# A change to a kernel

A Trainium2 kernel in raw Bass. Each change is traced through the code before it is run; then its result is given, and at the end why.

## The inputs

From the reference program:

~~~python
kernel_name = 'mk_early_fusion_d1_tok_img512_r4_0fade8'
~~~

The reference program's inputs, by name, type and shape:

~~~text
x: float32 [64, 3, 224, 224]
txt: float32 [64, 77, 128]
L0_tok_conv_w: float32 [768, 128]
L0_tok_conv_b: float32 [128]
L0_tok_cls_token: float32 [1, 1, 128]
L0_tok_pos_embed: float32 [1, 197, 128]
L0_tok_ln1_w: float32 [4, 128]
L0_tok_ln1_b: float32 [4, 128]
L0_tok_qkv_w: float32 [4, 128, 384]
L0_tok_qkv_b: float32 [4, 384]
L0_tok_proj_w: float32 [4, 128, 128]
L0_tok_proj_b: float32 [4, 128]
L0_tok_ln2_w: float32 [4, 128]
L0_tok_ln2_b: float32 [4, 128]
L0_tok_fc1_w: float32 [4, 128, 256]
L0_tok_fc1_b: float32 [4, 256]
L0_tok_fc2_w: float32 [4, 256, 128]
L0_tok_fc2_b: float32 [4, 128]
L0_tok_norm_w: float32 [128]
L0_tok_norm_b: float32 [128]
L0_attn_q_w: float32 [128, 128]
L0_attn_kv_w: float32 [256, 128]
L0_ffn_ln_g: float32 [128]
L0_ffn_ln_b: float32 [128]
L0_ffn_w_r: float32 [8, 128]
L0_ffn_b_r: float32 [8]
L0_ffn_W1: float32 [8, 128, 512]
L0_ffn_b1: float32 [8, 512]
L0_ffn_W2: float32 [8, 512, 128]
L0_ffn_b2: float32 [8, 128]
~~~

## The kernel

This version passes the check below. Parts that the changes do not touch are left out, as marked.

~~~python
from contextlib import ExitStack
import concourse.bass as bass
from concourse import mybir
F32 = mybir.dt.float32
BF16 = mybir.dt.bfloat16
F16 = mybir.dt.float16
ALU = mybir.AluOpType
ACT = mybir.ActivationFunctionType
AX = mybir.AxisListType
P = 128
BATCH = 64
HALF = BATCH // 2
DEPTH = 4
DIM = 128
# ... lines 15 to 22 left out
TXT = 77
EXPERTS = 8
EHID = 512
EPS = 1e-5
RT = 99
NVIT = 2 * RT
NALL = TXT + NVIT
ROWS = (TXT, RT, RT)
# ... lines 31 to 35 left out
PART = 64
NPAD = 276
VBIAS = 9
SLOTS = 4
G_EXP = 19
G_ALL = G_EXP + 6
LEAD = 2
# ... lines 43 to 50 left out
class Step:
    def __init__(self, i, u):
        if u >= SLOTS:
            i, u = i + 1, u - SLOTS
        elif u < 0:
# ... lines 56 to 59 left out
        self.sample = i * (SLOTS // 2) + (u // 2 + HALF * (u % 2))
    def at(self, d):
        return Step(self.i, self.u + d)
def job_order(spread):
    order = []
    for m in range(LEAD):
        order += [(name, m) for name in ("T", "Q", "K", "V", *spread)]
    order.append(("M", 0))
    for n in range(BATCH):
        if n + LEAD < BATCH:
            order.append(("T", n + LEAD))
        if n:
            order.append(("E0", n - 1))
        if n + LEAD < BATCH:
            order += [("Q", n + LEAD), ("K", n + LEAD), ("V", n + LEAD)]
        if n:
            order += [("E1", n - 1), ("E2", n - 1)]
        if n + LEAD < BATCH:
            order += [(name, n + LEAD) for name in spread]
        if n + 1 < BATCH:
            order.append(("M", n + 1))
    return order + [("E0", BATCH - 1), ("E1", BATCH - 1), ("E2", BATCH - 1)]
INNER = 5
def bank_of(T, name, s):
    if s.k is not None:
        at = T.jobs[(name, s.k)]
        return at % 2, at // 2
    k = INNER + (s.u - INNER) % SLOTS + SLOTS
    at = T.jobs[(name, k)]
    return at % 2, s.n * (T.per_step // 2) + (at // 2 - k * T.per_step // 2)
class Attention:
    def __init__(self, cross, sem):
        tag = "x_" if cross else "a_"
        self.cross = cross
        self.tiles = ([(0, TXT, TXT, 0), (1, RT, RT, TXT), (2, RT, RT - 1, TXT + RT)] if cross
                      else [(1, RT, RT, 0), (2, RT, RT - 1, RT)])
        self.nq = NALL if cross else NVIT
        self.nk = self.nq - 1
        self.hpu = 1 if cross else 2
        self.upt = HEADS // self.hpu
        self.units = len(self.tiles) * self.upt
        self.slots = [[] for _ in range(8)] + [[2 * w, 2 * w + 1] for w in range(8)] + [[16 + w] for w in range(8)]
        self.even_slots = [[w] for w in range(self.units)]
        if cross:
            self.even_slots, x = [], 0
            for w in range(self.units):
                count = 0 if w < 4 else 2 if w in (10, 12, 14, 16) else 1
                self.even_slots.append(list(range(x, x + count)))
                x += count
        self.cpj = 1 if cross else 2
# ... lines 110 to 120 stand in the diff
        self.hi_ready = sem(tag + "hi_ready")
        self.lo_ready = sem(tag + "lo_ready")
        self.plain_ready = sem(tag + "plain_ready")
# ... lines 124 to 128 left out
        self.link = sem(tag + "link")
        self.bias_added = sem(tag + "bias_added")
    def plain_at(self, s, w):
        return (self.slots if self.cross and s.u % 2 else self.even_slots)[w]
    def kv(self, s):
        return s.at(1 if s.u % 2 == 0 else -1) if self.cross else s
    def last_kv(self, s):
        return s.at(1) if self.cross and s.u % 2 == 0 else s
def fusion_kernel(nc, d, out):
    with ExitStack() as ctx:
        def sb(name, shape, dt=F32):
            return ctx.enter_context(nc.sbuf_tensor(name, shape, dt))
# ... lines 141 to 187 left out
        probs = sb("probs", [P, 4, 2 * NVIT])
        oT = sb("oT", [P, 2, NALL])
        rec = sb("rec", [P, 2, HEADS])
# ... lines 191 to 198 stand in the diff
        rr = sb("rr", [P, BATCH * 3])
        s1 = sb("s1", [P, BATCH * 3])
        s2 = sb("s2", [P, BATCH * 3])
# ... lines 202 to 224 left out
        plain = [ctx.enter_context(nc.psum_tensor(f"plain{i}", [P, 512], F32)) for i in range(2)]
        score = [ctx.enter_context(nc.psum_tensor(f"score{i}", [P, 512], F32)) for i in range(2)]
        outp = [ctx.enter_context(nc.psum_tensor(f"outp{i}", [P, 512], F32)) for i in range(2)]
# ... lines 228 to 234 left out
        emb_link = sem("emb_link")
# ... lines 236 to 250 left out
        m_link = sem("m_link")
        n_xn = sem("n_xn")
        n_w = sem("n_w")
        n_h = sem("n_h")
        n_link = sem("n_link")
# ... lines 256 to 288 left out
        passed_v = sem("passed_v")
# ... lines 290 to 292 left out
        def h_tile(b, t, rows=None):
            return h[0:ROWS[t] if rows is None else rows, bass.ds(b * (3 * DIM) + t * DIM, DIM)]
# ... lines 295 to 305 left out
        def _(sp):
# ... lines 307 to 309 left out
            with nc.allow_non_contiguous_dma(reason="small rows of constants"):
# ... lines 311 to 323 left out
                for t in range(2):
                    const(norm_rows[0:RT, t, :], d["norm"][t].partition_broadcast(RT))
# ... lines 326 to 330 left out
            sp.dma_start(h[0:TXT, :].rearrange("p (b t n) -> p b t n", b=BATCH, t=3)[:, :, 0, :],
                         d["txt"].rearrange("b p n -> p b n")).then_inc(txt_in, 16)
            def load_image(b, slot):
                img = imgs[slot].rearrange("p (g w) -> p g w", g=GRID)
                for half in range(2):
                    for c in range(3):
                        lo = half * SHIFT + c * PATCH
                        sp.dma_start(img[lo:lo + PATCH, :, 0:IMG - half * PIX],
                                     d["x"][bass.ds(b * 3 + c, 1), :, :, half * PIX:IMG]
                                     .rearrange("o p g w -> (o p) g w")).then_inc(img_in[slot], 16)
            for b in range(2):
                load_image(b, b)
            with sp.Fori(1, HALF) as i:
# ... lines 344 to 346 left out
            def load_attention(l):
                sp.dma_start(wqkv[:, :], d["qkv_w"][bass.ds(l, 1)].rearrange("o k n -> (o k) n")).then_inc(wa_in, 16)
                sp.dma_start(wproj[:, :], d["proj_w"][bass.ds(l, 1)].rearrange("o k n -> (o k) n")).then_inc(wa_in, 16)
                sp.dma_start(vec_a[:, :], d["vec"][bass.ds(l, 1), :, 0:5].rearrange("o k n -> (o k) n")).then_inc(wa_in, 16)
                sp.dma_start(row_a[0:RT, :], d["rows"][bass.ds(l * 2, 1), :].broadcast_to([RT, DIM])).then_inc(wa_in, 16)
            def load_mlp(l):
                sp.dma_start(wfc1[:, :], d["fc1_w"][bass.ds(l, 1)].rearrange("o k n -> (o k) n")).then_inc(wm_in, 16)
                sp.dma_start(wfc2[:, :, :], d["fc2_w"][bass.ds(l, 1)].rearrange("o (c k) n -> (o k) c n", c=2)).then_inc(wm_in, 16)
                sp.dma_start(vec_m[:, :], d["vec"][bass.ds(l, 1), :, 5:VBIAS].rearrange("o k n -> (o k) n")).then_inc(wm_in, 16)
                sp.dma_start(row_m[0:RT, :], d["rows"][bass.ds(l * 2 + 1, 1), :].broadcast_to([RT, DIM])).then_inc(wm_in, 16)
            with nc.allow_non_contiguous_dma(reason="small rows of constants"):
                load_attention(0)
                load_mlp(0)
                with sp.Fori(1, DEPTH) as l:
                    sp.wait_ge(A.link, l * (A.tail * BATCH))
                    load_attention(l)
                    sp.wait_ge(m_link, l * (4 * BATCH))
                    load_mlp(l)
            sp.wait_ge(X.link, X.tail * BATCH)
# ... lines 366 to 371 left out
            with sp.Fori(0, BATCH) as b:
                sp.wait_ge(e_h, b + 1)
                for t, lo, rows in ((0, NTOK, TXT), (1, 0, RT), (2, RT, RT - 1)):
                    sp.dma_start(out[bass.ds(b, 1), lo:lo + rows, :].rearrange("o p n -> (o p) n"),
                                 h_tile(b, t, rows)).then_inc(out_done, 16)
            sp.wait_ge(out_done, 16 * 3 * BATCH)
        @block.tensor
        def _(pe):
# ... lines 380 to 387 left out
                    mm = pe.matmul(misc[u][:, 0:NPATCH], wconv[0:SHIFT + CROWS, q, :],
                                   img[0:SHIFT + CROWS, :, :, q], start=(q == 0), stop=(q == PIX - 1))
                mm.then_inc(conv_done, 1)
# ... lines 391 to 397 stand in the diff
                mm.then_inc(emb_done, 1)
            conv(0, 0, True)
            conv(1, 1, True)
            embed(0, 0, True)
            embed(1, 1, True)
            with pe.Fori(1, HALF) as i:
# ... lines 404 to 407 left out
            def project(T, s, base, names, wq, wk, wv):
                y = yT[:, s.u % 2, :]
                for name in names:
                    bank, at = bank_of(T, name, s)
                    pe.wait_ge(T.job_taken[bank], base * T.phase_jobs + (at + 1))
                    if name == "T":
                        pe.wait_ge(T.xn_ready, base * BATCH + s.n + 1)
                        for t, (_, rows, _, col) in enumerate(T.tiles):
                            mm = pe.transpose(misc[bank][:, col:col + rows], xn[0:rows, s.u % 2, t, :],
                                              ident[0:rows, 0:rows])
                    elif name == "V":
                        for t, (_, rows, _, col) in enumerate(T.tiles):
                            mm = pe.matmul(misc[bank][0:rows, t * DIM:(t + 1) * DIM], y[:, col:col + rows], wv,
                                           start=True, stop=True)
                    else:
                        if name == "Q":
                            tbank, tat = bank_of(T, "T", s)
                            pe.wait_ge(T.job_taken[tbank], base * T.phase_jobs + (tat + 2))
# ... lines 426 to 428 left out
            def spread(T, s, base, name):
                bank, at = bank_of(T, name, s)
                pe.wait_ge(T.job_taken[bank], base * T.phase_jobs + (at + 1))
                pe.wait_ge(T.lo_ready, base * BATCH + s.n + 1)
                side = "qk".index(name[0])
                for j in range(T.cpj):
                    for part in range(2):
                        mm = pe.matmul(misc[bank][:, j * T.nq:(j + 1) * T.nq],
                                       parts[:, side, part, int(name[1]) * T.cpj + j, :],
                                       hilo[:, s.u % 2, part, side, 0:T.nq], start=(part == 0), stop=(part == 1))
                mm.then_inc(T.job_done[bank], 1)
            def spread_taken(T, s, base, names):
                for name in names:
                    bank, at = bank_of(T, name, s if name[0] == "q" else T.last_kv(s))
                    pe.wait_ge(T.job_taken[bank], base * T.phase_jobs + (at + 2))
            def plain_unit(T, s, base, w):
# ... lines 445 to 448 left out
                _, rows, _, col = T.tiles[w // T.upt]
# ... lines 450 to 454 left out
            def max_job(T, s, base):
                bank, at = bank_of(T, "M", s)
                pe.wait_ge(T.job_taken[bank], base * T.phase_jobs + (at + 1))
                pe.wait_ge(T.max_taken, (base * BATCH + s.n + 1) * T.units)
                low = misc[bank][:, :].bitcast(BF16)
                for t, (_, rows, _, col) in enumerate(T.tiles):
# ... lines 461 to 463 left out
            def score_unit(T, s, base, w):
                if w == 0:
                    spread_taken(T, s, base, [side + str(PAIRS // T.cpj - 1) for side in "kq"])
                    bank, at = bank_of(T, "M", s)
                    pe.wait_ge(T.job_taken[bank], base * T.phase_jobs + (at + 2))
# ... lines 469 to 478 left out
            def value_unit(T, s, base, w):
                if w == 0:
                    bank, at = bank_of(T, "V", T.kv(s))
                    pe.wait_ge(T.job_taken[bank], base * T.phase_jobs + (at + 2))
# ... lines 483 to 493 left out
            def back(T, s, base, tiles, name):
                bank, at = bank_of(T, name, s)
                pe.wait_ge(T.job_taken[bank], base * T.phase_jobs + (at + 1))
# ... lines 497 to 503 left out
            def end_job(T, s, base, j):
# ... lines 505 to 512 left out
                pe.wait_ge(T.job_taken[bank], base * T.phase_jobs + (at + 1))
                pbank, pat = bank_of(T, f"E{j - 1}", s)
                pe.wait_ge(T.job_taken[pbank], base * T.phase_jobs + (pat + 2))
# ... lines 516 to 523 left out
            def attention(T, base, w_all):
                wq, wk, wv = (w_all[:, k * DIM:(k + 1) * DIM] for k in range(3))
                for m in range(LEAD):
                    project(T, Step(0, m), base, "TQKV", wq, wk, wv)
                    for name in T.spread:
                        spread(T, Step(0, m), base, name)
# ... lines 530 to 532 left out
                def step(s):
                    ahead = s.k is None or s.k + LEAD < BATCH
                    more = s.k is None or s.k + 1 < BATCH
                    for w in range(T.units):
                        if w == 1 and s.k != 0:
                            end_job(T, s.at(-1), base, 0)
                        if w == 2 and ahead:
                            project(T, s.at(LEAD), base, "QKV", wq, wk, wv)
# ... lines 541 to 544 left out
                        if ahead:
                            for name in T.spread_at.get(w, ()):
                                spread(T, s.at(LEAD), base, name)
                        if w == 0 and ahead and T.cross:
                            project(T, s.at(LEAD), base, "T", wq, wk, wv)
                        score_unit(T, s, base, w)
                        if w == 0 and ahead and not T.cross:
                            project(T, s.at(LEAD), base, "T", wq, wk, wv)
# ... lines 553 to 563 left out
                with pe.Fori(1, BATCH // SLOTS - 1) as i:
# ... lines 565 to 570 left out
            def mlp(l):
# ... lines 572 to 585 left out
                    for c in range(2):
                        mm = pe.matmul(plain[u][:, c * NVIT:(c + 1) * NVIT], wfc1[:, c * P:(c + 1) * P],
                                       yT[:, u, 0:NVIT], start=True, stop=True)
                    mm.then_inc(m_f1, 1)
# ... lines 590 to 596 stand in the diff
                                           wfc2[:, c, :], start=(c == 0), stop=(c == 1))
                    mm.then_inc(m_f2, 1)
                turn(0, 0)
                turn(1, 1)
# ... lines 601 to 605 left out
                with pe.Fori(1, HALF - 1) as i:
# ... lines 607 to 613 left out
            with pe.Fori(0, DEPTH) as l:
# ... lines 615 to 622 left out
            def turn_all(bank, slot, done):
                for t, (_, rows, _, col) in enumerate(X.tiles):
                    mm = pe.transpose(misc[bank][:, col:col + rows], xn[0:rows, slot, t, :], ident[0:rows, 0:rows])
# ... lines 626 to 631 left out
            def router(n, u, first=False):
# ... lines 633 to 635 left out
                for t, (_, rows, _, col) in enumerate(X.tiles):
# ... lines 637 to 644 left out
            with pe.Fori(1, HALF - 1) as i:
# ... lines 646 to 657 left out
            def turn_gates(n):
                pe.wait_ge(e_gn, n + 1)
                pe.wait_ge(e_y, n + 1)
                for t, (_, rows, _, col) in enumerate(X.tiles):
# ... lines 662 to 726 left out
        def _(act):
# ... lines 728 to 736 left out
            def take(T, s, base, name):
                bank, at = bank_of(T, name, s)
                act.wait_ge(T.job_done[bank], base * T.phase_jobs + (at + 1))
                return misc[bank], T.job_taken[bank]
            def take_turned(T, s, base):
                ps, taken = take(T, s, base, "T")
                y = yT[:, s.u % 2, 0:T.nq]
                if T.cross:
                    act.activation(y, ps[:, 0:T.nq], ACT.Copy).then_inc(taken, 1)
                else:
                    act.activation(y, ps[:, 0:T.nq], ACT.Identity, bias=vec_a[:, 1:2],
                                   scale=vec_a[:, 0:1]).then_inc(taken, 1)
            def take_projection(T, s, base, used):
                if used:
                    act.wait_ge(T.lo_ready, base * BATCH + s.n - 1)
                for k, name in enumerate("QK"):
                    ps, taken = take(T, s, base, name)
                    dst = qk[:, s.u % 2, k, 0:T.nq]
                    if T.cross:
                        ins = act.activation(dst, ps[:, 0:T.nq], ACT.Copy, scale=1.0 if k else float(DIM) ** -0.5)
                    elif k:
                        ins = act.activation(dst, ps[:, 0:T.nq], ACT.Identity, bias=vec_a[:, 3:4])
                    else:
                        ins = act.activation(dst, ps[:, 0:T.nq], ACT.Identity, bias=qbias[:, :],
                                             scale=float(HD) ** -0.5)
                    ins.then_inc(taken, 1)
            def take_spread(T, s, base, name):
                ps, taken = take(T, s, base, name)
                c = int(name[1]) * T.cpj
                if name[0] == "q":
                    block = ps[:, 0:T.cpj * T.nq].rearrange("p (c n) -> p c n", c=T.cpj)
                    for half in range(2):
                        h0 = 2 * c + half
                        ins = act.activation(qst[half * PART:(half + 1) * PART, s.u, h0:h0 + 2 * T.cpj - 1:2, 0:T.nq],
                                             block[half * PART:(half + 1) * PART, :, :], ACT.Copy)
                    ins.then_inc(taken, 1)
                    return
                act.activation(kst[:, s.u, c:c + T.cpj, 0:T.nq],
                               ps[:, 0:T.cpj * T.nq].rearrange("p (c n) -> p c n", c=T.cpj),
                               ACT.Copy).then_inc(taken, 1)
            def take_value(T, s, base):
                ps, taken = take(T, s, base, "V")
# ... lines 779 to 783 left out
                act.activation(vaug[0:RT, s.u, first:first + 2, :, 0:HD], v[0:RT, first:first + 2],
                               ACT.Copy).then_inc(taken, 1)
            def take_max(T, s, base):
                ps, taken = take(T, s, base, "M")
# ... lines 788 to 792 left out
                act.activation(mT[:, s.u % 2, col:col + 2 * RT].rearrange("p (t n) -> p t n", t=2),
                               low[:, first * P:(first + 2) * P].rearrange("p (t n) -> p t n", t=2)[:, :, 0:RT],
                               ACT.Copy).then_inc(taken, 1)
            def take_output(T, s, base):
                act.wait_ge(T.pv_done, (base * BATCH + (s.n + 1)) * T.units)
                for c in range(2):
                    ins = act.activation(oT[:, c, 0:T.nq], outp[c][:, 0:T.nq], ACT.Copy)
                ins.then_inc(T.out_ready, 1)
            def exp_unit(T, s, base, w):
# ... lines 802 to 804 left out
                rows = T.tiles[w // T.upt][2]
                act.activation(probs[0:rows, w % 4, 0:T.hpu * T.nq], score[w % 2][0:rows, 0:T.hpu * T.nq],
                               ACT.Exp).then_inc(T.exp_ready, 1)
            def attention(T, base):
                for m in range(LEAD):
# ... lines 810 to 812 left out
                    for name in T.act_takes:
                        take_spread(T, Step(0, m), base, name)
                take_max(T, Step(0, 0), base)
                def step(s):
                    ahead = s.k is None or s.k + LEAD < BATCH
                    for w in range(T.units):
                        if w == 2 and ahead:
                            take_projection(T, s.at(LEAD), base, True)
                            take_value(T, s.at(LEAD), base)
                        if w == 3 and s.k != 0 and not T.cross:
                            take_heads(T, s.at(-1), base)
                        if ahead:
                            for name in T.spread_at.get(w, ()):
                                if name in T.act_takes:
                                    take_spread(T, s.at(LEAD), base, name)
                        if w == 0 and ahead and T.cross:
                            take_turned(T, s.at(LEAD), base)
                        exp_unit(T, s, base, w)
                        if w == 0 and ahead and not T.cross:
                            take_turned(T, s.at(LEAD), base)
# ... lines 833 to 835 left out
                def take_heads(T, s, base):
                    ps, taken = take(T, s, base, "E1")
                    act.activation(onT[:, :], ps[:, 0:NVIT], ACT.Copy).then_inc(taken, 1)
                for u in range(SLOTS):
                    step(Step(0, u))
                with act.Fori(1, BATCH // SLOTS - 1) as i:
# ... lines 842 to 845 left out
                if not T.cross:
                    take_heads(T, Step(BATCH // SLOTS - 1, SLOTS - 1), base)
            def mlp(l):
                def norm(n, u):
                    act.wait_ge(m_t, l * BATCH + n + 1)
                    act.activation(yT[:, u, 0:NVIT], misc[u][:, 0:NVIT], ACT.Identity, bias=vec_m[:, 1:2],
                                   scale=vec_m[:, 0:1]).then_inc(m_y, 1)
                def gelu(n, u):
                    act.wait_ge(m_f1, l * BATCH + n + 1)
                    for c in range(2):
                        ins = act.activation(gT[:, u, c, :], plain[u][:, c * NVIT:(c + 1) * NVIT], ACT.Gelu,
                                             bias=vec_m[:, 2 + c:3 + c])
                    ins.then_inc(m_g, 1)
                norm(0, 0)
                norm(1, 1)
                gelu(0, 0)
                with act.Fori(0, HALF - 1) as i:
                    for u in range(2):
# ... lines 864 to 870 stand in the diff
                attention(A, l)
                act.wait_ge(A.link, l * (A.tail * BATCH) + A.tail * BATCH)
                deviation(variances)
                act.wait_ge(wm_in, l * (16 * WM) + 16 * WM)
                mlp(l)
                act.wait_ge(m_link, l * (4 * BATCH) + 4 * BATCH)
                deviation(variances)
            act.wait_ge(n_link, 3 * BATCH)
            deviation(variances)
            attention(X, 0)
            act.wait_ge(X.link, X.tail * BATCH)
# ... lines 882 to 888 left out
            with act.Fori(0, HALF) as i:
# ... lines 890 to 901 left out
            def experts(n, u, first=False, last=False):
                for e in range(EXPERTS):
# ... lines 904 to 911 left out
                    if e == 4 and not last:
# ... lines 913 to 918 left out
            with act.Fori(1, HALF - 1) as i:
# ... lines 920 to 922 left out
            experts(BATCH - 1, 1, last=True)
# ... lines 924 to 926 left out
        def _(dve):
            dve.memset(big[32:64, 0:2 * GRID * IMG], 0.0)
            dve.memset(wconv[32:64, :, :], 0.0)
            dve.memset(on[:, :], 0.0).then_inc(setup_v, 1)
            dve.memset(vaug[:, :, :, :, :], 1.0)
            dve.memset(negm[:, :, :, :], 0.0)
# ... lines 933 to 939 stand in the diff
            dve.wait_ge(const_in, 16 * CONSTS)
            dve.tensor_copy(identb[:, :], ident[:, :])
            dve.tensor_copy(parts[:, :, :, :, :].rearrange("p a b c n -> p (a b c n)"), parts32)
            dve.tensor_copy(sel[:, :, :], sel32[:, :].unsqueeze(2).to_broadcast([P, HEADS, RT]))
            dve.tensor_tensor(posb[0:RT, :, :], on[0:RT, :].rearrange("p (t n) -> p t n", t=2),
                              probs[0:RT, 0, 0:2 * DIM].rearrange("p (t n) -> p t n", t=2),
# ... lines 946 to 974 stand in the diff
                dve.wait_ge(rs_ready, count)
            def normalise(b, slot, tiles, scale):
                for k, t in enumerate(tiles):
                    ins = dve.tensor_scalar(xn[0:ROWS[t], slot, k, :], h_tile(b, t), mean(b, t), stat(scale, b, t),
                                            ALU.subtract, ALU.mult)
                return ins
            def take(T, s, base, name):
                bank, at = bank_of(T, name, s)
                dve.wait_ge(T.job_done[bank], base * T.phase_jobs + (at + 1))
                return misc[bank], T.job_taken[bank], base * T.phase_jobs + (at + 2)
            def norm_rows_of(T, s, base, wait):
                if wait:
                    bank, at = bank_of(T, "T", s.at(-2))
                    dve.wait_ge(T.job_done[bank], base * T.phase_jobs + (at + 1))
                normalise(s.sample, s.u % 2, [t[0] for t in T.tiles], rs).then_inc(T.xn_ready, 1)
            def high_part(T, s, base):
                _, _, count = take(T, s, base, "K")
                bank, _ = bank_of(T, "K", s)
                dve.wait_ge(T.job_taken[bank], count)
                dve.tensor_copy(hilo[:, s.u % 2, 0, :, 0:T.nq], qk[:, s.u % 2, :, 0:T.nq]).then_inc(T.hi_ready, 1)
            def take_queries(T, s, base, name):
                ps, taken, _ = take(T, s, base, name)
                block = ps[:, 0:T.cpj * T.nq].rearrange("p (c n) -> p c n", c=T.cpj)
                for half in range(2):
                    h0 = 2 * int(name[1]) * T.cpj + half
                    ins = dve.tensor_copy(qst[half * PART:(half + 1) * PART, s.u, h0:h0 + 2 * T.cpj - 1:2, 0:T.nq],
                                          block[half * PART:(half + 1) * PART, :, :])
                ins.then_inc(taken, 1)
            def max_unit(T, s, base, w):
                dve.wait_ge(T.plain_ready, (base * BATCH + s.n) * T.units + (w + 1))
                t = w // T.upt
                rows = T.tiles[t][1]
# ... lines 1007 to 1011 left out
            def end_image(T, s, base):
                ps, taken, _ = take(T, s, base, "E0")
                v = base * (T.tail * BATCH) + s.n * T.tail
                o = ps[0:RT, 0:512].rearrange("p (t h x) -> p t h x", t=2, h=HEADS)
                dve.reciprocal(rec[0:RT, :, :].unsqueeze(3), o[:, :, :, HD:HD + 1]).then_inc(T.link, 1)
                dve.wait_ge(T.link, v + 1)
                dve.tensor_tensor(on[0:RT, :].rearrange("p (t h d) -> p t h d", t=2, h=HEADS), o[:, :, :, 0:HD],
                                  rec[0:RT, :, :].unsqueeze(3).to_broadcast([RT, 2, HEADS, HD]),
                                  ALU.mult).then_inc(taken, 1)
            def end_projected(T, s, base):
                ps, taken, count = take(T, s, base, "E2")
# ... lines 1023 to 1033 stand in the diff
                dve.wait_ge(T.link, v + 1)
                dve.tensor_tensor(on[0:rows, 0:DIM].rearrange("p (d h) -> p h d", h=HEADS), o[:, :, 0:HD],
                                  rec[0:rows, 0, :].unsqueeze(2).to_broadcast([rows, HEADS, HD]),
                                  ALU.mult).then_inc(taken, 1)
# ... lines 1038 to 1045 stand in the diff
                for m in range(LEAD):
                    high_part(T, Step(0, m), base)
                    for name in T.spread:
                        if name not in T.act_takes:
                            take_queries(T, Step(0, m), base, name)
                norm_rows_of(T, Step(0, LEAD), base, True)
                for w in range(T.units):
                    max_unit(T, Step(0, 0), base, w)
                def step(s):
                    inner = s.k is None
                    ahead = inner or s.k + LEAD < BATCH
                    more = inner or s.k + 1 < BATCH
                    for w in range(T.units):
                        if w == 1 and s.k != 0:
                            if T.cross:
# ... lines 1061 to 1063 left out
                        if w == 3:
                            if ahead:
                                high_part(T, s.at(LEAD), base)
                            if T.cross and s.k != 0:
                                end_cross(T, s.at(-1), base, 1)
                        if w == 5 and s.k != 0:
                            if T.cross:
# ... lines 1071 to 1078 stand in the diff
                                    take_queries(T, s.at(LEAD), base, name)
# ... lines 1080 to 1085 stand in the diff
                    step(Step(0, u))
                with dve.Fori(1, BATCH // SLOTS - 1) as i:
                    for u in range(SLOTS):
                        step(Step(i, u))
                for u in range(SLOTS):
                    step(Step(BATCH // SLOTS - 1, u))
                last = Step(BATCH // SLOTS - 1, SLOTS - 1)
                if T.cross:
                    for j in range(3):
                        end_cross(T, last, base, j)
# ... lines 1096 to 1124 stand in the diff
                dve.tensor_scalar(row_v[:, :], ident[:, :], 0.0, vec_a[:, 4:5], ALU.mult, ALU.add)
                dve.tensor_scalar(qbias[:, :], vec_a[:, 2:3], float(HD) ** -0.5, None, ALU.mult).then_inc(fold_v, 1)
                dve.wait_ge(fold_pe, l + 1)
                dve.tensor_tensor(row_a[0:RT, :], plain[0][0:RT, 0:DIM], row_a[0:RT, :], ALU.add).then_inc(fold_done, 1)
# ... lines 1129 to 1132 left out
            invert(2 * DEPTH + 1)
            def final_norm(n):
                for t in (1, 2):
# ... lines 1136 to 1151 stand in the diff
            count = [0]
            def link(ins):
                count[0] += 1
                ins.then_inc(g_v, 1)
                dve.wait_ge(g_v, count[0])
            r, r2 = rs[0:RT, :], rr[0:RT, :]
            pairs = mv[0:RT, :].rearrange("p (n s) -> p n s", s=2)
            dve.tensor_tensor(s2[0:RT, :], pairs[:, :, 1], r, ALU.mult).then_inc(fold_v, 1)
            dve.wait_ge(fold_v, DEPTH + 1)
            link(dve.tensor_tensor(s1[0:RT, :], s2[0:RT, :], r, ALU.mult))
            dve.wait_ge(sd_ready, 2 * DEPTH + 4)
            link(dve.reciprocal(s2[0:RT, :], sd[0:RT, :]))
            link(dve.tensor_tensor(r2, s2[0:RT, :], r, ALU.mult))
            link(dve.tensor_scalar(s1[0:RT, :], r, 1.0, None, ALU.add))
            link(dve.tensor_tensor(s2[0:RT, :], pairs[:, :, 0], r, ALU.mult))
            link(dve.memset(logit[:, :], 0.0))
# ... lines 1168 to 1171 left out
            def router_logits(n, u):
                dve.wait_ge(r_l, n + 1)
                for lo, k, rows in ((0, 1, TXT), (1, 2, RT)):
                    ins = dve.tensor_tensor(
                        logit[0:rows, bass.ds(n * 24 + lo * EXPERTS, k * EXPERTS)],
                        plain[u][0:rows, lo * EXPERTS:(lo + k) * EXPERTS], br2[0:rows, 0:k * EXPERTS], ALU.add)
                ins.then_inc(r_done, 1)
            for k in range(2):
                ins = dve.tensor_copy(br2[0:RT, k * EXPERTS:(k + 1) * EXPERTS], b_r[0:RT, :])
            link(ins)
# ... lines 1182 to 1185 left out
            with dve.Fori(0, HALF - 2) as i:
# ... lines 1187 to 1199 left out
            def pick(src, best, first, chosen):
                link(dve.tensor_reduce(top[0:RT, best, :], src, AX.X, ALU.max))
                link(dve.tensor_tensor(chosen, src, wide(best), ALU.is_equal))
                link(dve.tensor_tensor(chosen, chosen, ranks, ALU.mult))
                link(dve.tensor_reduce(top[0:RT, first, :], chosen, AX.X, ALU.max))
                link(dve.tensor_tensor(chosen, chosen, wide(first), ALU.is_equal))
            pick(L, 0, 4, TA)
            link(dve.scalar_tensor_tensor(out=L, in0=TA, scalar=-3.0e38, in1=L, op0=ALU.mult, op1=ALU.add))
            pick(L, 1, 5, TB)
            link(dve.tensor_tensor(top[0:RT, 2, :], top[0:RT, 1, :], top[0:RT, 0, :], ALU.subtract))
            assert count[0] == G_EXP
            dve.wait_ge(g_exp, 1)
            link(dve.tensor_scalar(top[0:RT, 4, :], top[0:RT, 3, :], 1.0, None, ALU.add))
            link(dve.reciprocal(top[0:RT, 0, :], top[0:RT, 4, :]))
            link(dve.tensor_tensor(top[0:RT, 1, :], top[0:RT, 3, :], top[0:RT, 0, :], ALU.mult))
            link(dve.tensor_tensor(TA, TA, wide(0), ALU.mult))
            link(dve.tensor_tensor(TB, TB, wide(1), ALU.mult))
# ... lines 1217 to 1221 left out
            def expert_gates(n):
                need(dve, e_gt, n)
                dve.sem_inc(passed_v, 1)
# ... lines 1225 to 1253 left out
            def scale_rows(n):
                for t in range(3):
                    ins = dve.tensor_scalar(h_tile(n, t), h_tile(n, t), stat(s1, n, t), stat(s2, n, t),
                                            ALU.mult, ALU.subtract)
                ins.then_inc(e_s, 1)
# ... lines 1259 to 1308 left out
        def _(pool):
# ... lines 1310 to 1314 left out
            def add_bias(b, row):
                pool.sem_inc(passed_p, 1)
                image = h_image(b).rearrange("p (t n) -> p t n", t=2)
                return pool.tensor_tensor(image, image, row.unsqueeze(1).to_broadcast([RT, 2, DIM]), ALU.add)
            def add_output_bias(T, s, base):
# ... lines 1320 to 1322 left out
                add_bias(s.sample, row_a[0:RT, :]).then_inc(T.bias_added, 1)
# ... lines 1324 to 1338 left out
            with pool.Fori(0, DEPTH) as l:
# ... lines 1340 to 1342 left out
                pool.sem_inc(passed_p, 1)
# ... lines 1344 to 1346 left out
            with pool.Fori(0, BATCH) as b:
                pool.wait_ge(n_xn, b + 1)
                pool.sem_inc(passed_p, 1)
# ... lines 1350 to 1354 left out
                pool.sem_inc(passed_p, 1)
                pool.tensor_tensor(image, image, norm_rows[0:RT, 1, :].unsqueeze(1).to_broadcast(wide),
                                   ALU.add).then_inc(n_h, 1)
# ... lines 1358 to 1401 left out
        for part in range(2):
# ... lines 1403 to 1444 left out
~~~

## The check

Each version is built for the chip and then run in the instruction-level simulator with its race detector on. The run must end, and the outputs must be finite and agree with the reference within bounds. A version can fail by a data race, a semaphore race, a deadlock, NaN or inf, wrong values, a read of memory that it has not written, or a refusal by the build. The simulator fills memory that was never written with NaN and refuses most reads of bytes that still belong to an earlier tile.

## Change 1, to the kernel above

~~~diff
--- before.py
+++ after.py
@@ -110,11 +110,11 @@
         self.spread = [f"{side}{c}" for side in "kq" for c in range(PAIRS // self.cpj)]
         self.spread_at = ({w + 6: self.spread[2 * w:2 * w + 2] for w in range(4)} if cross
                           else {6: ["k0", "k1"], 7: ["q0", "q1"]})
-        self.act_takes = self.spread[:len(self.spread) // 2] + ([] if cross else ["q0"])
+        self.act_takes = self.spread[:len(self.spread) // 2] + (["q1", "q3"] if cross else ["q0"])
         self.jobs = {job: at for at, job in enumerate(job_order(self.spread))}
         self.per_step = 8 + len(self.spread)
         self.phase_jobs = len(self.jobs) // 2
-        self.tail = 15 if cross else 4
+        self.tail = 9 if cross else 4
         self.xn_ready = sem(tag + "xn_ready")
         self.job_done = [sem(tag + f"job_done{i}") for i in range(2)]
         self.job_taken = [sem(tag + f"job_taken{i}") for i in range(2)]
@@ -191,8 +191,8 @@
         on = sb("on", [P, 2 * DIM])
         onT = sb("onT", [P, NVIT])
         gT = att[:, 0:4 * NVIT].rearrange("p (s c n) -> p s c n", s=2, c=2)
-        bn = sb("bn", [P, 3, 6])
-        ag = sb("ag", [P, 3, 2])
+        bn = sb("bn", [P, 2, 3, 6])
+        ag = sb("ag", [P, 2, 3, 2])
         mv = sb("mv", [P, BATCH * 6])
         sd = sb("sd", [P, BATCH * 3])
         rs = sb("rs", [P, BATCH * 3])
@@ -391,7 +391,7 @@
             def embed(b, u, first):
                 pe.wait_ge(conv_taken, b + 1)
                 if not first:
-                    pe.wait_ge(emb_link, b * 7 - 13)
+                    pe.wait_ge(emb_link, b * 4 - 7)
                 for t in range(2):
                     mm = pe.transpose(plain[u][0:RT, t * DIM:(t + 1) * DIM],
                                       eT[:, u, t * RT:(t + 1) * RT], ident[:, :])
@@ -590,7 +590,7 @@
                 def fc2(n, u, first=False):
                     pe.wait_ge(m_g, l * BATCH + n + 1)
                     if not first:
-                        pe.wait_ge(m_link, (l * BATCH + n) * 4 - 7)
+                        pe.wait_ge(m_link, (l * BATCH + n) * 4 - (7 + 2 * u))
                     for t in range(2):
                         for c in range(2):
                             mm = pe.matmul(score[u][0:RT, t * DIM:(t + 1) * DIM], gT[:, u, c, t * RT:(t + 1) * RT],
@@ -864,7 +864,7 @@
                         norm(i * 2 + (u + 2), u)
                         gelu(i * 2 + (u + 1), (u + 1) % 2)
                 gelu(BATCH - 1, 1)
-            act.wait_ge(emb_link, 7 * BATCH)
+            act.wait_ge(emb_link, 4 * BATCH)
             deviation(variances)
             with act.Fori(0, DEPTH) as l:
                 act.wait_ge(fold_done, l + 1)
@@ -933,7 +933,7 @@
             dve.memset(mv[:, :], 1.0)
             dve.memset(eT[:, :, :], 0.0)
             dve.memset(rec[:, :, :], 0.0)
-            dve.memset(bn[:, :, :], 0.0)
+            dve.memset(bn[:, :, :, :], 0.0)
             for T in (A, X):
                 for free in (*T.job_taken, T.out_ready):
                     dve.sem_inc(free, 1)
@@ -946,29 +946,37 @@
                               ALU.add).then_inc(setup_v, 1)
             dve.wait_ge(setup_v, 2)
             dve.wait_ge(txt_in, 16)
-            def stats(b, tiles, link, v):
+            def stats_rows(b, tiles, link, v, slot=0):
+                dve.wait_ge(link, v)
                 dve.sem_inc(passed_v, 1)
                 for t in tiles:
-                    ins = dve.bn_stats(bn[0:ROWS[t], t, :], h_tile(b, t))
+                    ins = dve.bn_stats(bn[0:ROWS[t], slot, t, :], h_tile(b, t))
                 ins.then_inc(link, 1)
-                dve.wait_ge(link, v + 1)
+            def stats_joined(tiles, link, v, slot=0):
+                dve.wait_ge(link, v)
                 dve.sem_inc(passed_v, 1)
                 for t in tiles:
-                    ins = dve.bn_aggr(ag[0:ROWS[t], t, :], bn[0:ROWS[t], t, :])
+                    ins = dve.bn_aggr(ag[0:ROWS[t], slot, t, :], bn[0:ROWS[t], slot, t, :])
                 ins.then_inc(link, 1)
-                dve.wait_ge(link, v + 2)
+            def stats_kept(b, tiles, link, v, slot=0):
+                dve.wait_ge(link, v)
+                if len(tiles) == 3:
+                    dve.tensor_copy(mv[0:TXT, bass.ds(b * 6, 2)], ag[0:TXT, slot, 0, :])
+                    tiles = tiles[1:]
                 t0, rows = tiles[0], ROWS[tiles[0]]
                 dve.tensor_copy(mv[0:rows, bass.ds(b * 6 + 2 * t0, 2 * len(tiles))],
-                                ag[0:rows, t0:t0 + len(tiles), :].rearrange("p t s -> p (t s)")).then_inc(link, 1)
+                                ag[0:rows, slot, t0:t0 + len(tiles), :].rearrange("p t s -> p (t s)")).then_inc(link, 1)
+            def stats(b, tiles, link, v):
+                stats_rows(b, tiles, link, v)
+                stats_joined(tiles, link, v + 1)
+                stats_kept(b, tiles, link, v + 2)
             with dve.Fori(0, HALF) as i:
                 for u in range(2):
                     b = i * 2 + u
                     dve.wait_ge(emb_done, b + 1)
                     dve.tensor_tensor(h_image(b), plain[u][0:RT, 0:2 * DIM],
                                       posb[0:RT, :, :].rearrange("p t n -> p (t n)"), ALU.add).then_inc(emb_link, 1)
-                    dve.wait_ge(emb_link, b * 7 + 1)
-                    stats(b, [1, 2], emb_link, b * 7 + 1)
-                    stats(b, [0], emb_link, b * 7 + 4)
+                    stats(b, [0, 1, 2], emb_link, b * 4 + 1)
             def invert(count):
                 dve.wait_ge(sd_ready, count)
                 dve.reciprocal(rs[0:RT, :], sd[0:RT, :]).then_inc(rs_ready, 1)
@@ -1023,11 +1031,21 @@
                 dve.wait_ge(T.bias_added, base * BATCH + s.n + 1)
                 b = s.sample
                 dve.tensor_tensor(h_image(b), ps[0:RT, 0:2 * DIM], h_image(b), ALU.add).then_inc(taken, 1)
-                dve.wait_ge(taken, count)
-                stats(b, [1, 2], T.link, base * (T.tail * BATCH) + s.n * T.tail + 1)
+            def end_stats(T, s, base, part):
+                link, v = T.link, base * (T.tail * BATCH) + s.n * T.tail + T.tail - 3
+                tiles = [t[0] for t in T.tiles]
+                if part == 0:
+                    if not T.cross:
+                        bank, at = bank_of(T, "E2", s)
+                        dve.wait_ge(T.job_taken[bank], base * T.phase_jobs + (at + 2))
+                    stats_rows(s.sample, tiles, link, v)
+                elif part == 1:
+                    stats_joined(tiles, link, v + 1)
+                else:
+                    stats_kept(s.sample, tiles, link, v + 2)
             def end_cross(T, s, base, j):
                 ps, taken, count = take(T, s, base, f"E{j}")
-                v = s.n * T.tail + 5 * j
+                v = s.n * T.tail + 2 * j
                 t, rows, _, _ = T.tiles[j]
                 o = ps[0:rows, 0:256].rearrange("p (h x) -> p h x", h=HEADS)
                 dve.reciprocal(rec[0:rows, 0, :].unsqueeze(2), o[:, :, HD:HD + 1]).then_inc(T.link, 1)
@@ -1038,8 +1056,6 @@
                 dve.wait_ge(taken, count)
                 b = s.sample
                 dve.tensor_tensor(h_tile(b, t), h_tile(b, t), on[0:rows, 0:DIM], ALU.add).then_inc(T.link, 1)
-                dve.wait_ge(T.link, v + 2)
-                stats(b, [t], T.link, v + 2)
             def attention(T, base):
                 for m in range(LEAD):
                     norm_rows_of(T, Step(0, m), base, False)
@@ -1071,8 +1087,14 @@
                                 end_cross(T, s.at(-1), base, 2)
                             else:
                                 end_projected(T, s.at(-1), base)
-                        if w == 6 and (inner or s.k + LEAD + 1 < BATCH):
+                        if w == 6 and s.k != 0:
+                            end_stats(T, s.at(-1), base, 0 if T.cross else 1)
+                        if w == 7 and s.k != 0 and T.cross:
+                            end_stats(T, s.at(-1), base, 2)
+                        if w == 6 and T.cross and (inner or s.k + LEAD + 1 < BATCH):
                             norm_rows_of(T, s.at(LEAD + 1), base, True)
+                        if w == 6 and s.k != 0 and T.cross:
+                            end_stats(T, s.at(-1), base, 1)
                         if ahead and T.cross:
                             for name in T.spread_at.get(w, ()):
                                 if name not in T.act_takes:
@@ -1080,6 +1102,10 @@
                         if more:
                             for x in T.plain_at(s, w):
                                 max_unit(T, s.at(1), base, x)
+                        if not T.cross and s.k != 0 and w in (5, 6):
+                            end_stats(T, s.at(-1), base, 0 if w == 5 else 2)
+                        if w == 6 and not T.cross and (inner or s.k + LEAD + 1 < BATCH):
+                            norm_rows_of(T, s.at(LEAD + 1), base, True)
                     if not T.cross and ahead:
                         take_queries(T, s.at(LEAD), base, "q1")
                 for u in range(SLOTS):
@@ -1096,29 +1122,39 @@
                 else:
                     end_image(T, last, base)
                     end_projected(T, last, base)
+                for part in range(3):
+                    end_stats(T, last, base, part)
             def mlp(l):
                 def norm(n, u, wait=True):
                     if wait:
                         dve.wait_ge(m_t, l * BATCH + n - 1)
                     normalise(n, u, [1, 2], rs).then_inc(m_xn, 1)
                 def residual(n, u):
-                    v = (l * BATCH + n) * 4
                     dve.wait_ge(m_f2, l * BATCH + n + 1)
                     dve.wait_ge(m_bias, l * BATCH + n + 1)
                     dve.tensor_tensor(h_image(n), score[u][0:RT, 0:2 * DIM], h_image(n), ALU.add).then_inc(m_link, 1)
-                    dve.wait_ge(m_link, v + 1)
-                    stats(n, [1, 2], m_link, v + 1)
+                def pair(a, ahead=2):
+                    b, v, tiles = a + 1, (l * BATCH + a) * 4, [1, 2]
+                    if ahead:
+                        norm(a + 3, 1)
+                    residual(a, 0)
+                    if ahead == 2:
+                        norm(a + 4, 0)
+                    stats_rows(a, tiles, m_link, v + 1)
+                    residual(b, 1)
+                    stats_joined(tiles, m_link, v + 2)
+                    stats_rows(b, tiles, m_link, v + 3, 1)
+                    stats_kept(a, tiles, m_link, v + 4)
+                    stats_joined(tiles, m_link, v + 5, 1)
+                    stats_kept(b, tiles, m_link, v + 7, 1)
                 norm(0, 0, False)
                 norm(1, 1, False)
                 norm(2, 0)
                 with dve.Fori(0, HALF - 2) as i:
-                    for u in range(2):
-                        norm(i * 2 + (u + 3), (u + 1) % 2)
-                        residual(i * 2 + u, u)
-                norm(BATCH - 1, 1)
-                for n in range(BATCH - 4, BATCH):
-                    residual(n, n % 2)
-            dve.wait_ge(emb_link, 7 * BATCH)
+                    pair(i * 2)
+                pair(BATCH - 4, 1)
+                pair(BATCH - 2, 0)
+            dve.wait_ge(emb_link, 4 * BATCH)
             dve.memset(qst_words, 0.0)
             with dve.Fori(0, DEPTH) as l:
                 dve.wait_ge(wa_in, l * (16 * WA) + 16 * WA)
@@ -1136,16 +1172,28 @@
                     ins = dve.tensor_scalar(h_tile(n, t), h_tile(n, t), mean(n, t), stat(rs, n, t),
                                             ALU.subtract, ALU.mult)
                 ins.then_inc(n_xn, 1)
-            def final_stats(n):
-                dve.wait_ge(n_h, n + 1)
-                stats(n, [1, 2], n_link, n * 3)
+            def final_stats(a):
+                v, tiles = a * 3, [1, 2]
+                for k in range(2):
+                    dve.wait_ge(n_h, a + (k + 1))
+                    if k:
+                        stats_rows(a + 1, tiles, n_link, v + 1, 1)
+                    else:
+                        dve.sem_inc(passed_v, 1)
+                        for t in tiles:
+                            ins = dve.bn_stats(bn[0:RT, 0, t, :], h_tile(a, t))
+                        ins.then_inc(n_link, 1)
+                for k in range(2):
+                    stats_joined(tiles, n_link, v + k + 1, k)
+                for k in range(2):
+                    stats_kept(a + k, tiles, n_link, v + k + 3, k)
             final_norm(0)
             final_norm(1)
-            with dve.Fori(0, BATCH - 2) as b:
-                final_norm(b + 2)
-                final_stats(b)
+            with dve.Fori(0, HALF - 1) as i:
+                final_norm(i * 2 + 2)
+                final_norm(i * 2 + 3)
+                final_stats(i * 2)
             final_stats(BATCH - 2)
-            final_stats(BATCH - 1)
             invert(2 * DEPTH + 2)
             attention(X, 0)
             invert(2 * DEPTH + 3)
~~~

### Trace

1. The hunks in diff order.
- `act_takes` for cross gains `"q1", "q3"`, and the cross `tail` goes 15 -> 9: `qst`, `misc`, `job_taken`, `X.link`.
- `bn` and `ag` gain a slot axis of 2 (96 bytes more per partition).
- `embed` waits `b * 4 - 7`; `fc2` waits `4n - (7 + 2 * u)`; ACT waits `4 * BATCH` on `emb_link`.
- The `bn` memset gets one more index.
- `stats` is split into `stats_rows`, `stats_joined` and `stats_kept`; the embed loop makes one call over three tiles.
- `end_projected` and `end_cross` lose their stats; `end_stats` is new.
- The step body places the three parts at w = 5, 6, 7 and moves the A `norm_rows_of` after `max_unit`. Three parts are appended after the last step.
- `mlp` becomes `pair`, and `final_stats` works on two samples.

2. Embed. Sample b issues the add (to 4b+1), rows (waits 4b+1, to 4b+2), joined (waits 4b+2, to 4b+3) and kept (waits 4b+3, to 4b+4). At b=0 that is 1, 2, 3, 4; at b=63 it ends at 256 = `4 * BATCH`, which both ACT and DVE await. `embed(b)` reuses `plain[u]` from b-2, whose add is 4(b-2)+1 = 4b-7, so the constant is exact. Can rows of b+1 overwrite `bn`, or joined overwrite `ag`, too early? Rows waits 4b+5, which needs kept of b and the new add.

3. `stats_kept` with three tiles writes `mv[0:77, 6b:6b+2]`, then `mv[0:99, 6b+2:6b+6]`; only the second copy increments. VectorE's queue is strict FIFO according to the Trainium skill, and its held and drain rules give the increments in issue order. The two copies write disjoint columns. `ag` was written for all three tiles by the joined part behind `wait_ge(link, v)`. The `rearrange` merges two contiguous [2] rows, so it is legal.

4. Phase A links, tail 4. `end_image`'s reciprocal brings `A.link` to 4n+1, and `end_stats` uses v = 4n + 4 - 3 = 4n+1. Rows waits 4n+1, joined 4n+2, kept 4n+3, ending at 4n+4. Order in a step: w=5 `end_projected`, max units, part 0; w=6 part 1, max units, part 2, then `norm_rows_of`. That is 0, 1, 2. The removed `dve.wait_ge(taken, count)` guarded the residual write of `h_image` before `bn_stats`. Part 0 has `wait_ge(T.job_taken[bank], base * T.phase_jobs + (at + 2))` for the same E2 of the same sample, the same number as `take` returns.

5. Does the later A `norm_rows_of` block PE? It makes `xn` for s+3, which PE reads for T at step s+1, w=0. Before it at w=6 DVE waits only for `plain_ready` of step s and its own links. Its wait on T(s+1) concerns a job issued in step s-1. No cycle appears in the printed lines; the PE `plain_unit` placement is left out.

6. Phase X links. `end_cross` j increments link twice (reciprocal, final add), so 6 for three tiles, plus 3 for stats = 9 = tail. v = 9n + 2j: the internal wait is 9n+2j+1. `end_stats` v = 9n+6: rows waits 9n+6, all three adds. Order: w=1, 3, 5 `end_cross` 0, 1, 2; w=6 part 0, norm, part 1; w=7 part 2. The end is 9n+9, and 576 at n=63 for the `X.tail * BATCH` waits.
 The deleted `wait_ge(T.link, v + 2)` also kept `on` from being overwritten while the add reads it. The next `end_cross` has `dve.wait_ge(T.link, v + 1)`, with v two higher, before its multiply. That total cannot be reached without the previous add. `rec` is protected by `dve.wait_ge(taken, count)` after the multiply. After the loop, `end_cross` 0..2 are followed by the parts in order.

7. q1 and q3 on ACT. For cpj = 1, `take_spread("q1")` uses c=1, h0 = 2+half, slice h0:h0+1:2, one head; this matches `take_queries`. DVE skips names in `act_takes`, so each job has one taker. Source and destination are PSUM and SBUF, legal for ScalarE.

8. `score_unit` at w=0 awaits, of the spread jobs, only k3 and q3 (`spread_taken`), and it awaits M. Formerly DVE took q2 before q3, so q3 implied q2. Now q2 is DVE and q3 is ACT: can a score read `qst` before q2 landed? The spread jobs are consecutive and banks alternate, so q2 and the job two places later share a bank. In the prelude q2(0) is at 10 and T(1) at 12; q2(1) is at 22 and M(0) at 24. Later, M follows q3 directly, so M(s-1) shares q2(s)'s bank. PE issues that job only after `wait_ge(T.job_taken[bank], ... (at + 1))`, which includes q2's taking, and this precedes step s. The same holds for the last samples: spread 63 is followed by M(62). Closed by the bank wait in `max_job` or `project`.

9. `hilo` reuse: DVE no longer takes q3(s), so what tells `high_part(s+2)` that the q3 matmuls have read `hilo`? It waits for K(s+2)'s `job_done`. Before K(s+2) PE has issued further jobs in q3's bank, each after ACT took q3, and the Trainium skill says matmuls complete in program order. Ordered.

10. Deadlock in X at w=8 and 9: PE's q1 needs k3 taken (ACT, w=7), q2 needs q0 taken (DVE, w=8), q3 needs q1 taken (ACT, w=8, before `exp_unit` 8). Each taker reaches its take without needing a later PE job. The prelude orders agree too: ACT takes k0..k3, q1, q3; DVE takes q0, q2.

11. MLP. With v = 4(64l+a) the issue values are: residual a v+1, rows a v+2, residual b v+3, joined a v+4, rows b v+5, kept a v+6, joined b v+7, kept b v+8. The waits are rows a v+1, joined a v+2, rows b v+3, kept a v+4, joined b v+5, kept b v+7. Each equals its producer's value. Some waits are below the issued total, but all increments come from one in-order engine, so no other increment can meet them first.
 `fc2`: u=0, n=a+2 needs 4a+1 = 4n-7; u=1, n=a+3 needs 4a+3 = 4n-9. Both match `7 + 2 * u`, so `score[u]` is free.

12. `pair` norms: a=0 gives 3 and 4, a=58 gives 61 and 62, `pair(60, 1)` gives 63, `pair(62, 0)` none. The order norm(a+3), residual(a), norm(a+4), residual(b) is the former one, so PE's lookahead is unaffected. Slot 0 and slot 1 keep the two samples' `bn` and `ag` apart; the next pair's rows waits v+9, past kept b.

13. `final_stats`, v = 3a: rows v+1, v+2; joined v+3, v+4; kept v+5, v+6. The waits are v+1 for rows b, v+1 and v+2 for joined, v+3 and v+4 for kept. The first `bn_stats` has no link wait; is the previous joined still reading `bn`? The previous pair's kept parts already waited v_prev+4, past both joined. `ag` reuse waits v+1, past the previous kept. The loop runs a = 0..60, then 62; total 192 = `3 * BATCH`. Norms reach 63.

14. Phase changes: `bn` and `ag` slot 0 move between semaphores. `wait_ge(emb_link, 4 * BATCH)`, and `invert` behind ACT's full-link waits, separate the phases. Left-out lines that might use a literal X tail, `bn` or `ag` cannot be judged.

15. No fault was found. The riskiest new access is the score read of the `qst` heads from q2, now that q3 no longer implies them; `pe.wait_ge(T.job_taken[bank], base * T.phase_jobs + (at + 1))` in the following same-bank job closes it. The forecast is a pass.

Verdict before the run: it passes the check (chance of passing: 87 in 100).

### Result

The version passed the check.

## Why change 1 passed

A near version deadlocked:

~~~text
DeadlockException: Deadlock detected!
simulate(): machine quiescent with 10 timeline(s) still parked — deadlock:
  Core 0: DVE waits for PE, PE waits for DVE.
  The program has branches, so an instruction said to be still to come may never run.
  Core 0: DVE is stuck at I-17912 (FusedRegOps, just before kernel.py:977): emb_done (Sem107) is 5 and must be >= 6. PE I-375 (Matmult, kernel.py:396) adds 1 on each pass of its loop, and PE is stuck in that loop at I-382; 1 more instruction would add to it.
[cut]
~~~

From that version to this one:

~~~diff
--- before.py
+++ after.py
@@ -392,5 +392,5 @@
                 pe.wait_ge(conv_taken, b + 1)
                 if not first:
-                    pe.wait_ge(emb_link, b * 7 - 13)
+                    pe.wait_ge(emb_link, b * 4 - 7)
                 for t in range(2):
                     mm = pe.transpose(plain[u][0:RT, t * DIM:(t + 1) * DIM],
~~~

The place where this change could most easily break is the count shared by DVE and PE on `emb_link`. The new `stats(b, [0, 1, 2], emb_link, b * 4 + 1)` makes each sample add 4 (add, rows, joined, kept). `plain[u]` of sample b is free once sample b-2's add has brought the count to 4(b-2)+1. The line that keeps it right is `pe.wait_ge(emb_link, b * 4 - 7)`, the same number.

The near version kept `b * 7 - 13`. Its waits are 1, 8 and 15 for b = 2, 3, 4, against at most 4, 8 and 12 after samples 0 to b-2, and 8, 12 and 16 after sample b-1, so they can pass. `embed(5)` needs 22, while DVE has added 4 x 5 = 20 after samples 0 to 4. DVE then waits `emb_done` >= 6 for sample 5, and PE never issues that transpose. The message shows this: `emb_done` is 5, must be >= 6, and PE is stuck in the loop holding I-375. As printed it does not name PE's wait at I-382, but the two versions differ only in this `emb_link` wait, and the arithmetic stops it at sample 5.

The rule, from the code: a wait derived from increments per sample must change with that number. A simulator pass settles nothing about the chip.

The trace in hindsight. The forecast was right. Step 2 decided it: it recounted four increments per sample and found 4(b-2)+1 = 4b-7 exact. No count in the trace is wrong, but step 3 claims too much: the Trainium skill (VectorE: DVE Perf Modes) holds only some instructions and says that the drain is not a data-visibility fence, so these rules do not give increments in issue order. Steps 4, 6, 11 and 13 recount the other link counts correctly: X 9 per sample and 576 in all, `m_link` 4n-7 and 4n-9, `n_link` 192. Step 5 rested on the left-out placement of `plain_unit`, and step 14 left open unseen uses of a literal tail, `bn` or `ag`; the pass settles both for the simulator. The trace named step 8's `qst` read as riskiest; its bank-order argument holds, though the near version failed at the wait step 2 had checked.

To carry over. When a change alters how many increments a sample adds to a semaphore, recompute every wait on it in every engine, and run the first several samples, since a stale larger multiplier can pass early and block only later (here at sample 5).
